# A change to a kernel

A Trainium2 kernel in raw Bass. Each change is traced through the code before it is run; then its result is given, and at the end why.

## The inputs

From the reference program:

~~~python
kernel_name = 'mk_seq_postln_d1_jaxref_r8_7d66d2'
~~~

The reference program's inputs, by name, type and shape:

~~~text
L0_attn_x: float32 [4, 1024, 256]
L0_attn_in_proj_w: float32 [1160, 256]
L0_attn_conv_w: float32 [640, 4]
L0_attn_conv_b: float32 [640]
L0_attn_dt_bias: float32 [8]
L0_attn_A_log: float32 [8]
L0_attn_D: float32 [8]
L0_attn_ssm_norm_w: float32 [512]
L0_attn_out_proj_w: float32 [256, 512]
L0_attn_norm_mamba_w: float32 [256]
L0_attn_norm_moe_w: float32 [256]
L0_attn_gate_w: float32 [8, 256]
L0_attn_w1: float32 [8, 1024, 256]
L0_attn_w2: float32 [8, 256, 1024]
L0_attn_sp1_w: float32 [128, 256]
L0_attn_sp1_b: float32 [128]
L0_attn_sp2_w: float32 [128, 128]
L0_attn_sp2_b: float32 [128]
L0_attn_harm_w: float32 [5, 128]
L0_attn_harm_b: float32 [5]
L0_attn_unc_w: float32 [1, 128]
L0_attn_unc_b: float32 [1]
L0_attn_tox_w: float32 [1, 128]
L0_attn_tox_b: float32 [1]
L0_ffn_w_gate: int8 [256, 1024]
L0_ffn_w_up: int8 [256, 1024]
L0_ffn_w_down: int8 [1024, 256]
L0_ffn_s_gate: float32 [1024]
L0_ffn_s_up: float32 [1024]
L0_ffn_s_down: float32 [256]
~~~

## The kernel

This version passes the check below. Parts that the changes do not touch are left out, as marked.

~~~python
from contextlib import ExitStack
import concourse.bass as bass
from concourse import mybir
F32 = mybir.dt.float32
F32R = mybir.dt.float32r
I32 = mybir.dt.int32
U32 = mybir.dt.uint32
I8 = mybir.dt.int8
ALU = mybir.AluOpType
ACT = mybir.ActivationFunctionType
AX = mybir.AxisListType
P = 128
D = 256
KD = D // P
# ... lines 15 to 19 left out
NH = 8
HD = DI // NH
CONV = DI + 2 * NS
KC = CONV // P
TAPS = 4
PROJ = 2 * DI + 2 * NS + NH
COL_X, COL_BC, COL_DT = DI, 2 * DI, 2 * DI + 2 * NS
GT = 512
CH = GT // P
NG = T // GT
# ... lines 30 to 49 left out
def flat(ap):
    return ap.rearrange("p a b -> p (a b)")
def wait(eng, sem, value):
    if value > 0:
        eng.wait_ge(sem, value)
FFN_W = 2 * KD * FF + KF * D
MAX_ITEMS = 2 * T // ROWS + NE
NQ = CH * NG
SEQ = L // P
LA_T, DECAYS, CONVS, X_INS = 2, 6, 3, 3
# ... lines 60 to 71 left out
    def __call__(self, instruction, passed=None):
# ... lines 73 to 77 left out
def inters(q):
    return q - (q + SEQ - 1) // SEQ
def keeps(q):
    return q - q // SEQ
def mids(q):
    return inters(q) - q // SEQ
def window(it):
    return (it + 5) // CH, (it + 1) % CH
def mamba_phase(nc, io, dram, cst, routing):
    with ExitStack() as ctx:
# ... lines 88 to 91 left out
        ident, le, gt, lt, ones = cst["ident"], cst["le"], cst["gt"], cst["lt"], cst["ones"]
        half, zero1 = cst["half"], cst["zero1"]
        w_hi = sb("w_hi", [P, KD, PROJ], F32R)
        w_lo = sb("w_lo", [P, KD, PROJ], F32R)
# ... lines 96 to 100 left out
        conv_w = sb("conv_w", [P, KC, TAPS])
        conv_b = sb("conv_b", [P, KC])
# ... lines 103 to 111 left out
        h_hi = sb("h_hi", [P, KD, GT], F32R)
        h_lo = sb("h_lo", [P, KD, GT], F32R)
# ... lines 114 to 118 left out
        la_t = sb("la_t", [P, LA_T, NH, P])
        decay = sb("decay", [P, DECAYS, NH, P])
        raw = sb("raw", [P, 2, KC, TAPS - 1 + GT])
        conv = sb("conv", [P, CONVS, GT])
        xbc = sb("xbc", [P, 2, KC, GT])
        c_low = sb("c_low", [NS, 2, GT])
# ... lines 125 to 155 left out
        bank = [ctx.enter_context(nc.psum_tensor(f"bank{i}", [P, 512], F32)) for i in range(8)]
        proj_ps = bank[0:2]
# ... lines 158 to 163 left out
        s = {n: sem(n) for n in (
            "weights_in", "small_in", "w_split", "w_scaled", "a_exp", "a_ready", "iota_ready", "sides_ready",
            "x_loaded0", "x_loaded1", "x_loaded2", "ss_ready", "ms_ready", "rs_ready", "xn_ready", "ht_done",
            "h_hi_ready", "h_lo_ready", "dt_done", "soft_in", "soft_exp", "soft_link", "la_ready", "cum_done",
            "pex_ready", "dtend_ready", "lat_ready", "seg_done", "decay_ready", "tile_done", "raw_ready",
            "tap_ready", "conv_link", "conv_ready", "xbc_ready", "c_moved0", "c_moved1", "halo_ready",
            "z_done", "z_ready", "s1_done", "b_ready", "cb_ready", "xdt_ready", "m_ready", "xend_ready",
            "statep_ready", "inter_done", "intra_done", "state_done", "state_ready", "yin_ready", "ytok_ready",
            "yg_ready", "yss_ready", "yt_done", "yt_ready", "out_done", "ms2_ready", "rs2_ready", "h1_ready",
            "xres_ready", "hss_ready", "ms3_ready", "rs3_ready", "xm_ready", "xmt_done", "xmt_ready",
            "logit_done", "logit_ready", "route_link", "hot_ready", "rank_done", "rank_read", "rows_ready",
            "xres_stored", "xm_sent", "counts_link")}
# ... lines 176 to 181 stand in the diff
                wait(sp, s["xres_ready"], CH * (g - X_INS + 1))
                sp.dma_start(x_in[:, g % X_INS], io["x"][g]).then_inc(s[f"x_loaded{g % X_INS}"], 16)
            def project(g):
                sp.wait_ge(s["xbc_ready"], KC * g + 1)
                sp.dma_start(c_low[:, g % 2], xbc[NS:2 * NS, g % 2, KC - 1, :]).then_inc(s[f"c_moved{g % 2}"], 16)
            def store(g):
                wait(sp, s["xres_stored"], 16 * g)
                sp.wait_ge(s["xres_ready"], CH * (g + 1))
                sp.dma_start(dram["x_res"][g], x_res[:, g % 2]).then_inc(s["xres_stored"], 16)
            load(0)
            w_stage = decay[:].rearrange("p a h t -> p (a h t)")[:, 0:KD * PROJ].rearrange("p (k n) -> p k n", k=KD)
# ... lines 193 to 210 left out
            sp.wait_ge(s["xres_stored"], 16 * NG)
            sp.wait_ge(s["c_moved0"], 16 * NG // 2)
            sp.wait_ge(s["c_moved1"], 16 * NG // 2)
        @block.gpsimd
        def _(pool):
            nc.gpsimd.iota(iota_e[:], pattern=[[1, NE]], base=0, channel_multiplier=0,
                           allow_small_or_imprecise_dtypes=True).then_inc(s["iota_ready"], 1)
            nc.gpsimd.iota(base_e[:], pattern=[[REGION, NE]], base=0, channel_multiplier=0,
                           allow_small_or_imprecise_dtypes=True).then_inc(s["iota_ready"], 1)
            def norm(g):
# ... lines 221 to 229 stand in the diff
            def decayed_state(q):
                pool.wait_ge(s["state_ready"], keeps(q))
                pool.wait_ge(s["pex_ready"], q // CH + 1)
                at = 2 * CH * NH + q % CH * NH // 2
                nc.gpsimd.tensor_tensor(state_p[:], state[:], bcast(pex[:, q // CH % 2, at:at + NH // 2], 2, HD),
                                        ALU.mult).then_inc(s["statep_ready"], 1)
            def y_norm(q):
                pool.wait_ge(s["ms2_ready"], q + 1)
                nc.gpsimd.tensor_tensor(tail_stat[:, q % 2, 2:3], tail_stat[:, q % 2, 1:2], half[:, 0:1], ALU.pow)\
                    .then_inc(s["rs2_ready"], 1)
            def h1_norm(q):
                pool.wait_ge(s["ms3_ready"], q + 1)
                nc.gpsimd.tensor_tensor(tail_stat[:, q % 2, 5:6], tail_stat[:, q % 2, 4:5], half[:, 0:1], ALU.pow)\
                    .then_inc(s["rs3_ready"], 1)
            def send(g, chunks):
                if chunks[0] == 0:
                    pool.wait_ge(s["rows_ready"], g + 1)
                    wait(pool, s["xm_sent"], 16 * 2 * CH * g)
                for c in chunks:
                    for k in range(2):
                        n = 2 * c + k
# ... lines 251 to 257 stand in the diff
                    h1_norm(it - 2)
# ... lines 259 to 278 stand in the diff
            pool.wait_ge(s["xm_sent"], 16 * 2 * CH * NG)
        @block.scalar
        def _(act):
            def squares(g):
                act.wait_ge(s[f"x_loaded{g % X_INS}"], 16 * (g // X_INS + 1))
                wait(act, s["ms_ready"], g)
                wait(act, s["ht_done"], KD * g)
                for c in range(CH):
                    nc.scalar.activation(x_norm[:, c], x_in[:, g % X_INS, c, :], ACT.Square,
                                         accum_out=stat[:, 0, c:c + 1]).then_inc(s["ss_ready"], 1)
            def h_parts(g):
                for k in range(KD):
                    act.wait_ge(s["ht_done"], KD * g + k + 1)
                    nc.scalar.activation(h_hi[:, k], proj_ps[1 - k][:], ACT.Copy, scale=nm_w[:, k:k + 1])\
                        .then_inc(s["h_hi_ready"], 1)
            def softplus(g):
                act.wait_ge(s["soft_in"], g + 1)
                nc.scalar.preload_act_table_set("natural_log_exp_and_others")
                nc.scalar.activation(soft[:, 2], soft[:, 1], ACT.Exp).then_inc(s["soft_exp"], 1)
                act.wait_ge(s["soft_exp"], 2 * g + 1)
                nc.scalar.activation(soft[:, 3], soft[:, 2], ACT.Ln, bias=1.0).then_inc(s["soft_exp"], 1)
            def sums_exp(g):
                act.wait_ge(s["cum_done"], g + 1)
                nc.scalar.activation(pex[:, g % 2], cum_ps, ACT.Exp).then_inc(s["pex_ready"], 1)
            def seg_exp(g, c):
                q = CH * g + c
# ... lines 305 to 316 stand in the diff
                act.wait_ge(s["raw_ready"], n + 1)
                wait(act, s["xbc_ready"], n - CONVS + 1)
                nc.scalar.activation(conv[:, n % CONVS], raw[:, g % 2, k, TAPS - 1:], ACT.Identity,
                                     bias=conv_b[:, k:k + 1], scale=conv_w[:, k, TAPS - 1:]).then_inc(s["tap_ready"], 1)
            def conv_out(g, i):
                k, n = tile_of(i), KC * g + i
                act.wait_ge(s["conv_ready"], n + 1)
                wait(act, s["intra_done"], CH * (g - 1))
                if k == KC - 1 and g >= 2:
                    act.wait_ge(s[f"c_moved{g % 2}"], 16 * (g // 2))
                nc.scalar.activation(xbc[:, g % 2, k, :], conv[:, n % CONVS], ACT.Silu).then_inc(s["xbc_ready"], 1)
            def z_out(g, c):
# ... lines 329 to 331 left out
                nc.scalar.activation(z_act[:, g % 2, c, :], proj_ps[1 - c % 2][:], ACT.Silu).then_inc(s["z_ready"], 1)
# ... lines 333 to 346 left out
            def yt_out(q):
                act.wait_ge(s["yt_done"], q + 1)
                wait(act, s["out_done"], q)
                nc.scalar.activation(flat(y_t[:]), yt_ps[:], ACT.Copy).then_inc(s["yt_ready"], 1)
# ... lines 351 to 357 left out
                g, c = divmod(q, CH)
                act.wait_ge(s["rs3_ready"], q + 1)
                if c == 0:
                    wait(act, s["xm_sent"], 16 * 2 * CH * (g - 1))
                nc.scalar.activation(xm[:, g % 2, c, :], h1[:, q % 2], ACT.Copy, scale=tail_stat[:, q % 2, 5:6])\
                    .then_inc(s["xm_ready"], 1)
            def xmt_out(q):
                act.wait_ge(s["xmt_done"], q + 1)
                wait(act, s["logit_done"], q)
                nc.scalar.activation(xm_t[:], xmt_ps, ACT.Copy).then_inc(s["xmt_ready"], 1)
# ... lines 368 to 400 stand in the diff
                    tap(g, 2)
                if ahead and w == 2:
                    z_out(g, 0)
                    z_out(g, 1)
                if ahead and w == 3:
                    sums_exp(g)
                    seg_exp(g, 0)
                if 0 <= it - 2:
                    xmt_out(it - 2)
                if scan:
                    yt_out(it)
# ... lines 412 to 433 stand in the diff
            mm = nc.tensor.matmul
            def split_mm(out, a_hi, a_lo, b_hi, b_lo, first, last):
                mm(out, a_hi, b_hi, start=first, stop=False)
                mm(out, a_hi, b_lo, start=False, stop=False)
                return mm(out, a_lo, b_hi, start=False, stop=last)
# ... lines 439 to 445 stand in the diff
                    i.then_inc(s["ht_done"], 1)
            def dt_proj(g, c):
                if c == 0:
                    wait(pe, s["yg_ready"], CH * g - 3)
                t = slice(c * P, (c + 1) * P)
                for k in range(KD):
                    i = split_mm(dt_ps[:, c * NH:(c + 1) * NH], h_hi[:, k, t], h_lo[:, k, t],
                                 w_hi[:, k, COL_DT:], w_lo[:, k, COL_DT:], k == 0, k == KD - 1)
                if c == CH - 1:
                    i.then_inc(s["dt_done"], 1)
            def tile(g, i):
                n = KC * g + i
                if i == 0:
                    if g == 0:
# ... lines 460 to 471 stand in the diff
                t = slice(c * P, (c + 1) * P)
                if c < 2:
                    pe.wait_ge(s["raw_ready"], KC * g + KC - 1 + c)
                else:
                    pe.wait_ge(s["z_ready"], CH * g + c - 1)
                for k in range(KD):
                    r = split_mm(proj_ps[1 - c % 2][:], h_hi[:, k, t], h_lo[:, k, t],
                                 w_hi[:, k, 0:DI], w_lo[:, k, 0:DI], k == 0, k == KD - 1)
                r.then_inc(s["z_done"], 1)
            def sums(g):
                if g == 0:
                    pe.wait_ge(s["sides_ready"], 1)
                pe.wait_ge(s["la_ready"], g + 1)
                wait(pe, s["yg_ready"], CH * g - 1)
                for n, m in enumerate((le, gt)):
                    mm(cum_ps[:, 32 * n:32 * n + 32], m[:], la[:].rearrange("p c h -> p (c h)"), start=True, stop=True)
                to = cum_ps[:, 64:80].rearrange("p (c h) -> p c h", c=CH)
                mm(to, side[:, NS:3 * NS], la[:, :, 0:NH // 2], start=True, stop=False)
                mm(to, side[:, 0:2 * NS], la[:, :, NH // 2:], start=False, stop=True).then_inc(s["cum_done"], 1)
            def seg(g, c):
                q = CH * g + c
                pe.wait_ge(s["lat_ready"], q + 1)
# ... lines 494 to 502 stand in the diff
                t = slice(c * P, (c + 1) * P)
                if q % SEQ:
                    pe.wait_ge(s["state_ready"], keeps(q))
                    wait(pe, s["yin_ready"], inters(q))
                    wait(pe, s["xmt_ready"], q - 2)
                    wait(pe, s["yt_ready"], q)
                    mm(inter_ps[0], c_low[:, g % 2, t], flat(state[0:NS]), start=True, stop=True)\
                        .then_inc(s["inter_done"], 1)
                    mm(inter_ps[1], xbc[NS:2 * NS, g % 2, KC - 1, t], flat(state[NS:2 * NS]),
# ... lines 512 to 517 left out
                for k in range(KI):
                    mm(intra_ps[:, k * P:(k + 1) * P], xbc[:, g % 2, k, t], d_diag[:, k], start=k == 0, stop=False)
                pe.wait_ge(s["m_ready"], q + 1)
                pe.wait_ge(s["xdt_ready"], q + 1)
                for h in range(NH):
                    i = mm(intra_ps[:, h * HD:(h + 1) * HD], decay[:, q % DECAYS, h, :], x_dt[:, q % 2, h, :],
                           start=False, stop=h == NH - 1)
                i.then_inc(s["intra_done"], 1)
            def hand_on(q):
# ... lines 527 to 529 left out
                xe = flat(x_end[:, q % 2])
                mm(state_ps, b_tok[:, q % 2, NS:3 * NS], xe[:, 0:DI // 2], start=True, stop=False)
                mm(state_ps, b_tok[:, q % 2, 0:2 * NS], xe[:, DI // 2:], start=False, stop=True)\
                    .then_inc(s["state_done"], 1)
            def front(q):
                g, c = divmod(q, CH)
                t = slice(c * P, (c + 1) * P)
                if c == 0:
                    pe.wait_ge(s["xbc_ready"], KC * (g + 1))
# ... lines 539 to 545 left out
                nc.tensor.transpose(bt_ps, xbc[0:NS, g % 2, KC - 1, t], ident[0:NS, 0:NS])
                mm(cb_ps, xbc[0:NS, g % 2, KC - 1, t], c_low[:, g % 2, t], start=True, stop=True)\
                    .then_inc(s["s1_done"], 1)
            def y_transposes(q):
                pe.wait_ge(s["yg_ready"], q + 1)
                wait(pe, s["yt_ready"], q)
                wait(pe, s["yin_ready"], inters(q + 1))
# ... lines 553 to 555 left out
            def out_proj(q):
# ... lines 557 to 560 left out
                for k in range(KI):
                    i = mm(out_ps, y_t[:, k, :], w_out[:, k, :], start=k == 0, stop=k == KI - 1)
                i.then_inc(s["out_done"], 1)
            def xm_transposes(q):
# ... lines 565 to 567 left out
                wait(pe, s["yin_ready"], inters(min(q + 3, NQ)))
                for k in range(KD):
                    i = nc.tensor.transpose(xmt_ps[:, k * P:(k + 1) * P], xm[:, g % 2, c, k * P:(k + 1) * P], ident[:])
                i.then_inc(s["xmt_done"], 1)
            def gate_logits(q):
                pe.wait_ge(s["xmt_ready"], q + 1)
                wait(pe, s["logit_ready"], q)
                pe.wait_ge(s["state_ready"], keeps(min(q + 3, NQ)))
                pe.wait_ge(s["h1_ready"], min(q + 2, NQ))
                for k in range(KD):
                    i = mm(logit_ps, xm_t[:, k * P:(k + 1) * P], gate_w[:, k], start=k == 0, stop=k == KD - 1)
# ... lines 579 to 590 stand in the diff
                    within(it)
                if 0 <= it - 1 < NQ:
                    out_proj(it - 1)
# ... lines 594 to 603 stand in the diff
                    tile(g, 3)
                    dt_proj(g, 1)
                if ahead and w == 2:
                    z_tile(g, 0)
                    z_tile(g, 1)
                if ahead and w == 3:
                    sums(g)
                    seg(g, 0)
                if scan and it % SEQ != SEQ - 1:
                    hand_on(it)
                if 0 <= it - 2:
                    xm_transposes(it - 2)
# ... lines 616 to 626 stand in the diff
                    dt_proj(g, 3)
# ... lines 628 to 636 stand in the diff
        @block.vector
        def _(dve):
            tt, stt, ts = nc.vector.tensor_tensor, nc.vector.scalar_tensor_tensor, nc.vector.tensor_scalar
            nc.vector.memset(raw[:, 0, :, 0:TAPS - 1], 0.0).then_inc(s["halo_ready"], 1)
            nc.vector.memset(b_tok[:], 0.0)
            nc.vector.memset(side[:, 0:NS], 0.0)
            nc.vector.memset(side[:, 2 * NS:], 0.0)
            nc.vector.memset(side[:, NS:2 * NS], 1.0).then_inc(s["sides_ready"], 1)
            dve.wait_ge(s["small_in"], 16 * SMALL_DMAS)
            ts(a_neg[:], a_log[:], A_LOG_MAX, None, ALU.min).then_inc(s["a_exp"], 1)
# ... lines 647 to 652 left out
                i = ts(gate_w[:, k], gate_w[:, k], moe_w[:, k:k + 1], None, ALU.mult)
            i.then_inc(s["w_scaled"], 1)
            dve.wait_ge(s["a_exp"], 2)
            ts(a_neg[:], a_neg[:], -1.0, None, ALU.mult).then_inc(s["a_ready"], 1)
            w_stage = decay[:].rearrange("p a h t -> p (a h t)")[:, 0:KD * PROJ].rearrange("p (k n) -> p k n", k=KD)
            dve.wait_ge(s["weights_in"], 16)
            for k in range(KD):
                nc.vector.tensor_copy(w_hi[:, k], w_stage[:, k]).then_inc(s["w_split"], 1)
            for k in range(KD):
                dve.wait_ge(s["w_split"], k + 1)
# ... lines 663 to 672 stand in the diff
                        .then_inc(s["xn_ready"], 1)
            def h_parts(g):
                for k in range(KD):
                    dve.wait_ge(s["h_hi_ready"], KD * g + k + 1)
                    stt(h_lo[:, k], proj_ps[1 - k][:], nm_w[:, k:k + 1], h_hi[:, k].bitcast(F32),
                        ALU.mult, ALU.subtract).then_inc(s["h_lo_ready"], 1)
            def softplus_in(g):
                link = Link(dve, s["soft_link"], SOFT_LINKS * g)
                v = soft[:, 0]
                dve.wait_ge(s["dt_done"], g + 1)
                link(tt(v, dt_ps, dt_bias[:].rearrange("p c h -> p (c h)"), ALU.add))
                stt(soft[:, 1], v, -1.0, v, ALU.mult, ALU.min).then_inc(s["soft_in"], 1)
# ... lines 685 to 702 left out
            def end_weights(g):
                dve.wait_ge(s["pex_ready"], g + 1)
                wait(dve, s["xend_ready"], keeps(CH * (g - 1)))
                tt(dt_end[:, g % 2], dt[:, g % 2], pex[:, g % 2, 32:64], ALU.mult).then_inc(s["dtend_ready"], 1)
            def halo(g):
                dve.wait_ge(s["raw_ready"], KC * g)
                nc.vector.tensor_copy(raw[:, 1, :, 0:TAPS - 1], raw[:, 0, :, GT:]).then_inc(s["halo_ready"], 1)
            def convolve(g, i):
                k, n = tile_of(i), KC * g + i
                dve.wait_ge(s["tap_ready"], n + 1)
                dve.wait_ge(s["halo_ready"], (g + 1) // 2 + 1)
                link = Link(dve, s["conv_link"], (TAPS - 2) * n)
                acc = conv[:, n % CONVS, :]
                for m in range(TAPS - 1):
                    r = stt(acc, raw[:, g % 2, k, m:m + GT], conv_w[:, k, m:m + 1], acc, ALU.mult, ALU.add)
                    if m < TAPS - 2:
                        link(r)
                r.then_inc(s["conv_ready"], 1)
            def middle(q):
                g, c = divmod(q, CH)
                if q % SEQ:
                    dve.wait_ge(s["inter_done"], 2 * inters(q + 1))
                    wait(dve, s["ytok_ready"], inters(q))
# ... lines 726 to 729 left out
                    i.then_inc(s["yin_ready"], 1)
                    dve.wait_ge(s["yin_ready"], inters(q + 1))
                    dve.wait_ge(s["intra_done"], q + 1)
                    tt(intra_ps[:], flat(y_in[:]), intra_ps[:], ALU.add).then_inc(s["ytok_ready"], 1)
                    dve.wait_ge(s["ytok_ready"], inters(q + 1))
# ... lines 735 to 740 left out
            def hand_on(q):
                dve.wait_ge(s["state_done"], keeps(q + 1))
                wait(dve, s["inter_done"], 2 * inters(q + 1))
                if q % SEQ:
                    dve.wait_ge(s["statep_ready"], mids(q + 1))
                    tt(flat(state[:]), flat(state_p[:]), state_ps, ALU.add).then_inc(s["state_ready"], 1)
                else:
                    nc.vector.tensor_copy(flat(state[:]), state_ps).then_inc(s["state_ready"], 1)
            def front(q):
# ... lines 750 to 760 left out
                dve.wait_ge(s["decay_ready"], 2 * q + 2)
                dve.wait_ge(s["cb_ready"], q + 1)
                m = decay[:, q % DECAYS]
# ... lines 764 to 790 left out
            def route_a(g):
                link = Link(dve, s["route_link"], ROUTE_LINKS * g)
                dve.wait_ge(s["logit_ready"], CH * (g + 1))
                for c in range(CH):
                    r = nc.vector.max(top[:, c, :], logits[:, g % 2, c, :])
                link(r)
                for c in range(CH):
                    r = nc.vector.max_index(top_i[:, c, :], top[:, c, :], logits[:, g % 2, c, :])
                link(r)
                link(nc.vector.tensor_copy(top_f[:], top_i[:]))
                wait(dve, s["rank_done"], g)
                for k in range(2):
                    r = tt(hot[:, k], bcast(iota_e[:], 1, CH), top_f[:, :, k:k + 1].to_broadcast([P, CH, NE]),
                           ALU.is_equal)
                link(r)
                tt(hot[:, 2], hot[:, 0], hot[:, 1], ALU.add).then_inc(s["hot_ready"], 1)
                link(tt(gap_all[:, CH * g:CH * (g + 1)], top[:, :, 1], top[:, :, 0], ALU.subtract))
                return link
            def route_b(g, link):
# ... lines 810 to 812 left out
                link(tt(rank[:], run[:, 0:CH, :], rank_in[:, 0:32].rearrange("p (c e) -> p c e", c=CH), ALU.add))
                for k in range(2):
                    r = tt(picked[:, k], rank[:], hot[:, k], ALU.mult)
                link(r)
                for k in range(2):
                    r = nc.vector.tensor_reduce(row_f[:, :, k], picked[:, k], AX.X, ALU.add)
                link(r)
                wait(dve, s["xm_sent"], 16 * 2 * CH * (g - 1))
                nc.vector.tensor_copy(row_u[:, g % 2, :], flat(row_f[:])).then_inc(s["rows_ready"], 1)
                link(nc.vector.tensor_copy(rows_all[:, 2 * CH * g:2 * CH * (g + 1)], flat(row_f[:])))
# ... lines 823 to 847 stand in the diff
                    residual(it - 1)
                if 0 <= it + 1 < NQ:
                    front(it + 1)
# ... lines 851 to 870 stand in the diff
            link = Link(dve, s["counts_link"], 1)
            row = slice(0, 1)
            end, n_rows, n_items, before = run[:, 0, :], run[:, 1, :], run[:, 2, :], run[:, 3, :]
            link(nc.vector.memset(table[:], 0))
            link(nc.vector.tensor_copy(table[:, PAD_ROW:PAD_ROW + NE], end[row]))
            link(tt(n_rows, end, base_e[:], ALU.subtract))
            link(ts(n_rows, n_rows, float(ROWS - 1), None, ALU.add))
            link(nc.vector.tensor_copy(items_i[:], n_rows))
            link(ts(items_i[:], items_i[:], ROWS.bit_length() - 1, None, ALU.arith_shift_right))
            link(nc.vector.tensor_copy(table[:, ITEMS:ITEMS + NE], items_i[row, :]))
# ... lines 881 to 886 left out
def expert_phase(nc, io, dram, cst, routing):
    with ExitStack() as ctx:
# ... lines 889 to 895 left out
        w_hi = sb("w_hi", [P, 2, W1 + W2], F32R)
        w_lo = sb("w_lo", [P, 2, W1 + W2], F32R)
# ... lines 898 to 909 left out
        bank = [ctx.enter_context(nc.psum_tensor(f"e_bank{i}", [P, 512], F32)) for i in range(7)]
        h_ps, xt_ps, y_ps = bank[0:pairs], bank[pairs], bank[pairs + 1:]
        s = {n: sem(n) for n in (
            "w_in", "w_split", "w_ready", "zeros_ready", "pad_filled", "back_filled", "x_in", "xt_done", "x_hi_ready",
            "x_lo_ready", "h_done", "h_act_ready", "h_hi_ready", "h_lo_ready", "y_done", "y_out",
# ... lines 915 to 945 left out
        def _(pool):
            passed = Pass(pool, s["pool_passed"])
            nc.gpsimd.memset(zeros[:], 0.0).then_inc(s["zeros_ready"], 1)
            def split(e, par):
                pool.wait_ge(s["w_in"], 16 * (e + 1))
                passed()
                for n in range(2):
                    t = slice(n * half_w, (n + 1) * half_w)
                    nc.gpsimd.tensor_copy(w_hi[:, par, t], stage[:, t]).then_inc(s["w_split"], 1)
                    pool.wait_ge(s["w_split"], 2 * e + n + 1)
                    nc.gpsimd.tensor_tensor(w_lo[:, par, t], stage[:, t], w_hi[:, par, t].bitcast(F32),
# ... lines 957 to 978 left out
        def _(act):
            act.sem_inc(s["y_out"], 1)
            act.sem_inc(s["y_stored"], 16)
            nc.scalar.activation(share[:, 1], gap_all[:], ACT.Exp).then_inc(s["share_exp"], 1)
# ... lines 983 to 988 left out
            for n in range(2):
                t = slice(n * half_w, (n + 1) * half_w)
                nc.scalar.activation(w_hi[:, 0, t], stage[:, t], ACT.Copy).then_inc(s["w_split"], 1)
# ... lines 992 to 996 left out
            def body(e, par, items, first):
                with act.Fori(0, items) as g:
                    i = first + g
                    for p in range(pairs):
# ... lines 1001 to 1003 left out
                        nc.scalar.activation(flat(h_hi[:, 2 * p:2 * p + 2]), h_ps[p][:], ACT.Silu)\
# ... lines 1005 to 1023 left out
        def _(pe):
# ... lines 1025 to 1028 left out
            mm = nc.tensor.matmul
            def transposes(i):
                pe.wait_ge(s["x_in"], 16 * (i + 1))
                for k in range(KD):
                    for r in range(RT):
                        t = nc.tensor.transpose(xt_ps[:, k * ROWS + r * P:k * ROWS + (r + 1) * P],
                                                x_rows[:, r, k * P:(k + 1) * P], ident[:])
                t.then_inc(s["xt_done"], 1)
            transposes(0)
            def body(e, par, items, first):
                pe.wait_ge(s["w_ready"], 2 * (e + 1))
                passed()
                w1h = w_hi[:, par, 0:W1].rearrange("p (k f) -> p k f", k=KD)
                w1l = w_lo[:, par, 0:W1].rearrange("p (k f) -> p k f", k=KD)
                w2h = w_hi[:, par, W1:].rearrange("p (k d) -> p k d", k=KF)
                w2l = w_lo[:, par, W1:].rearrange("p (k d) -> p k d", k=KF)
                with pe.Fori(0, items) as g:
                    i = first + g
                    pe.wait_ge(s["x_lo_ready"], KD * (i + 1))
                    for p in range(pairs):
                        pe.wait_ge(s["h_lo_ready"], pairs * i + 1)
                        for n in range(2):
                            f = 2 * p + n
                            out = h_ps[p][:, n * ROWS:(n + 1) * ROWS]
                            for k in range(KD):
                                t = slice(f * P, (f + 1) * P)
                                mm(out, w1h[:, k, t], x_hi[:, k], start=k == 0, stop=False)
                                mm(out, w1h[:, k, t], x_lo[:, k], start=False, stop=False)
                                r = mm(out, w1l[:, k, t], x_hi[:, k], start=False, stop=k == KD - 1)
# ... lines 1058 to 1061 left out
                    for r, p in order:
                        pe.wait_ge(s["h_lo_ready"], pairs * i + p + 2)
                        for k in (2 * p, 2 * p + 1):
                            t = slice(r * P, (r + 1) * P)
                            out = y_ps[r][:, 0:D]
                            mm(out, h_hi[:, k, t], w2h[:, k], start=k == 0, stop=False)
                            mm(out, h_hi[:, k, t], w2l[:, k], start=False, stop=False)
                            m = mm(out, h_lo[:, k, t], w2h[:, k], start=False, stop=k == KF - 1)
# ... lines 1070 to 1073 left out
        def _(dve):
            tt, stt, ts = nc.vector.tensor_tensor, nc.vector.scalar_tensor_tensor, nc.vector.tensor_scalar
            dve.sem_inc(s["h_lo_ready"], 1)
# ... lines 1077 to 1086 left out
            for n in range(2):
                t = slice(n * half_w, (n + 1) * half_w)
                dve.wait_ge(s["w_split"], n + 1)
                tt(w_lo[:, 0, t], stage[:, t], w_hi[:, 0, t].bitcast(F32), ALU.subtract).then_inc(s["w_ready"], 1)
# ... lines 1091 to 1098 left out
            def body(e, par, items, first):
                with dve.Fori(0, items) as g:
                    i = first + g
                    dve.wait_ge(s["y_done"], i + 1)
                    for p in range(pairs):
# ... lines 1104 to 1106 left out
                        tt(flat(h_lo[:, 2 * p:2 * p + 2]), h_ps[p][:],
                           flat(h_hi[:, 2 * p:2 * p + 2]).bitcast(F32), ALU.subtract).then_inc(s["h_lo_ready"], 1)
# ... lines 1109 to 1112 left out
def ffn_phase(nc, io, dram, cst, routing, out):
    with ExitStack() as ctx:
# ... lines 1115 to 1129 left out
        norm = sb("norm", [P, 3, CH])
        x1 = sb("x1", [P, X1_BUFS, CH, D])
        x_hi = sb("x_hi", [P, 2, KD, GT], F32R)
        x_lo = sb("x_lo", [P, 2, KD, GT], F32R)
        gate = sb("gate", [P, 2, GT])
        fused = sb("fused", [P, FUSED, GT])
        f_hi = sb("f_hi", [P, 2, KF, GT], F32R)
        f_lo = sb("f_lo", [P, 2, KF, GT], F32R)
# ... lines 1138 to 1142 left out
        bank = [ctx.enter_context(nc.psum_tensor(f"f_bank{i}", [P, 512], F32)) for i in range(8)]
# ... lines 1144 to 1171 left out
        def _(pool):
# ... lines 1173 to 1188 left out
            deviation(0, norm, "var_ready", "x1_ready", "rs_ready")
            for g in range(NG + 2):
                if g + 1 < NG:
                    deviation(g + 1, norm, "var_ready", "x1_ready", "rs_ready")
# ... lines 1193 to 1197 left out
        def _(act):
            act.wait_ge(s["scales_in"], 32)
            def normalize(to, x, tile, done):
                for c in range(CH):
                    i = nc.scalar.activation(to[:, c], x[:, c], ACT.Identity, bias=tile[:, 2, c:c + 1],
                                             scale=tile[:, 1, c:c + 1])
                i.then_inc(s[done], 1)
            def scale1(g):
# ... lines 1206 to 1208 left out
                normalize(x1[:, g % X1_BUFS], mixed, norm, "x1_ready")
# ... lines 1210 to 1243 left out
        def _(pe):
            mm = nc.tensor.matmul
            def transposes(g):
                pe.wait_ge(s["x1_ready"], g + 1)
                if g:
                    pe.wait_ge(s["x_lo_ready"], KD * g)
                for k in range(KD):
                    for c in range(CH):
                        i = nc.tensor.transpose(xt_ps[k][:, c * P:(c + 1) * P],
                                                x1[:, g % X1_BUFS, c, k * P:(k + 1) * P], ident[:])
                    i.then_inc(s["xt_done"], 1)
            def unit(g, f):
# ... lines 1256 to 1259 left out
                for w_t, ps, done, freed in ((wg, gate_ps, "gate_done", "gate_ready"),
# ... lines 1261 to 1263 left out
                    for k in range(KD):
                        mm(ps[f % 2][:], w_t[:, k, t], x_hi[:, g % 2, k], start=k == 0, stop=False)
                        i = mm(ps[f % 2][:], w_t[:, k, t], x_lo[:, g % 2, k], start=False, stop=k == KD - 1)
                    i.then_inc(s[done], 1)
            def down(g, f):
# ... lines 1269 to 1272 left out
                for k in range(KF // 2 * (f % 2), KF // 2 * (f % 2 + 1)):
# ... lines 1274 to 1276 left out
                    mm(o, f_hi[:, g % 2, k, t], wd[:, k], start=k == 0, stop=False)
                    i = mm(o, f_lo[:, g % 2, k, t], wd[:, k], start=False, stop=k == KF - 1)
# ... lines 1279 to 1292 left out
        def _(dve):
# ... lines 1294 to 1325 left out
            def mix_moments(g):
                moments(g, 0, mv, norm, "mix_stats", "mix_moments", "var_ready")
            def mix_shift(g):
                shift(g, mv, norm, "rs_ready", "shift_ready")
# ... lines 1330 to 1406 left out
def build(nc, io, out):
# ... lines 1408 to 1412 left out
    with ExitStack() as ctx:
        def sb(name, shape, dt=F32):
            return ctx.enter_context(nc.sbuf_tensor(name, shape, dt))
        cst = {n: sb(n, [P, P]) for n in ("ident", "le", "gt", "lt", "ones")}
# ... lines 1417 to 1427 left out
        cst["started"] = ctx.enter_context(nc.semaphore("constants_ready"))
        with nc.semaphore("filled") as filled, nc.Block() as block:
            @block.gpsimd
            def _(pool):
                nc.gpsimd.memset(cst["zero1"][:], 0.0)
                nc.gpsimd.memset(cst["half"][:], -0.5)
                for n in ("ident", "le", "gt", "lt", "ones"):
# ... lines 1435 to 1437 left out
                for n, op, mult, step in (("ident", ALU.not_equal, 1, -1), ("le", ALU.is_ge, -1, 1),
                                          ("gt", ALU.is_gt, 1, -1), ("lt", ALU.is_gt, -1, 1)):
# ... lines 1440 to 1448 left out
def kernel(**inputs):
# ... lines 1450 to 1459 left out
    arrays = {
# ... lines 1461 to 1464 left out
        "conv_w": cols(arr("L0_attn_conv_w"), KC),
        "conv_b": cols(arr("L0_attn_conv_b"), KC),
# ... lines 1467 to 1486 left out
~~~

## The check

Each version is built for the chip and then run in the instruction-level simulator with its race detector on. The run must end, and the outputs must be finite and agree with the reference within bounds. A version can fail by a data race, a semaphore race, a deadlock, NaN or inf, wrong values, a read of memory that it has not written, or a refusal by the build. The simulator fills memory that was never written with NaN and refuses most reads of bytes that still belong to an earlier tile.

## Change 1, to the kernel above

~~~diff
--- before.py
+++ after.py
@@ -176,6 +176,10 @@
         block = ctx.enter_context(nc.Block())
         def tile_of(i):
             return (i + KC - 1) % KC
+        def tile_bank(i):
+            return (1, 0, 0, 1, 0)[i]
+        def seg_bank(c, h):
+            return (1 - h, 1 - h, h, 1 - h)[c]
         @block.sync
         def _(sp):
             def load(g):
@@ -221,9 +225,11 @@
                 pool.wait_ge(s["ms_ready"], g + 1)
                 nc.gpsimd.tensor_tensor(stat[:, 2, :], stat[:, 1, :], half[:], ALU.pow)\
                     .then_inc(s["rs_ready"], 1)
-            def spread(g, c):
+            def spread(g, c, it):
                 n = CH * g + c
                 pool.wait_ge(s["la_ready"], g + 1)
+                if it > 0:
+                    pool.wait_ge(s["yin_ready"], inters(min(it + 1, NQ)))
                 wait(pool, s["seg_done"], 2 * (n - LA_T + 1))
                 nc.gpsimd.tensor_tensor(la_t[:, n % LA_T], bcast(la[:, c, :], 2, P), bcast(le[:], 1, NH), ALU.mult)\
                     .then_inc(s["lat_ready"], 1)
@@ -251,7 +257,7 @@
                         nc.gpsimd.indirect_dma_start(
                             out=dram["sent"], out_offset=bass.IndirectOffsetOnAxis(ap=row_u[:, g % 2, n:n + 1], axis=0),
                             in_=xm[:, g % 2, c, :], in_offset=None).then_inc(s["xm_sent"], 16)
-            for it in range(-6, NQ + 2):
+            for it in range(-7, NQ + 2):
                 g, w = window(it)
                 ahead = 0 <= g < NG
                 if 0 <= it - 2:
@@ -259,20 +265,18 @@
                 if 0 <= it < NQ and 0 < it % SEQ < SEQ - 1:
                     decayed_state(it)
                 if w == 2:
+                    if 0 <= g + 1 < NG:
+                        norm(g + 1)
                     if 0 <= g - 3:
                         send(g - 3, (0, 1))
-                if w == 3:
-                    if ahead:
-                        spread(g, 0)
-                        spread(g, 1)
-                    if 0 <= g + 1 < NG:
-                        norm(g + 1)
+                if ahead and w == 3:
+                    spread(g, 0, it)
+                    spread(g, 1, it)
                 if w == 0 and 0 <= g - 1 < NG:
-                    spread(g - 1, 3)
+                    spread(g - 1, 2, it)
+                    spread(g - 1, 3, it)
                 if 0 <= it < NQ:
                     y_norm(it)
-                if ahead and w == 3:
-                    spread(g, 2)
                 if w == 2 and 0 <= g - 3:
                     send(g - 3, (2, 3))
             send(NG - 1, (0, 1, 2, 3))
@@ -305,12 +309,12 @@
                 wait(act, s["intra_done"], q - DECAYS + 1)
                 for h in range(2):
                     act.wait_ge(s["seg_done"], 2 * q + h + 1)
-                    nc.scalar.activation(flat(decay[:, q % DECAYS, 4 * h:4 * h + 4]), proj_ps[1 - h][:], ACT.Exp)\
+                    nc.scalar.activation(flat(decay[:, q % DECAYS, 4 * h:4 * h + 4]), proj_ps[seg_bank(c, h)][:], ACT.Exp)\
                         .then_inc(s["decay_ready"], 1)
             def raw_out(g, i):
                 act.wait_ge(s["tile_done"], KC * g + i + 1)
                 wait(act, s["conv_ready"], KC * (g - 1))
-                nc.scalar.activation(raw[:, g % 2, tile_of(i), TAPS - 1:], proj_ps[i % 2][:], ACT.Identity)\
+                nc.scalar.activation(raw[:, g % 2, tile_of(i), TAPS - 1:], proj_ps[tile_bank(i)][:], ACT.Identity)\
                     .then_inc(s["raw_ready"], 1)
             def tap(g, i):
                 k, n = tile_of(i), KC * g + i
@@ -368,33 +372,35 @@
             act.wait_ge(s["small_in"], 16 * SMALL_DMAS)
             act.wait_ge(s["a_exp"], 1)
             nc.scalar.activation(a_neg[:], a_neg[:], ACT.Exp).then_inc(s["a_exp"], 1)
-            for it in range(-6, NQ + 2):
+            for it in range(-7, NQ + 2):
                 g, w = window(it)
                 ahead, scan = 0 <= g < NG, 0 <= it < NQ
                 if 0 <= it - 2:
                     normalize(it - 2)
+                if ahead and w == 1:
+                    conv_out(g, 0)
                 if ahead and w == 2:
-                    conv_out(g, 1)
+                    conv_out(g, 2)
                     softplus(g)
-                if w == 3 and 0 <= g + 1 < NG:
+                if w == 2 and 0 <= g + 1 < NG:
                     squares(g + 1)
                 if scan:
                     y_squares(it)
                 if ahead and w == 1:
-                    conv_out(g, 0)
+                    conv_out(g, 1)
                 if ahead and w == 2:
-                    conv_out(g, 2)
-                    tap(g, 3)
+                    conv_out(g, 3)
+                    tap(g, 4)
                 if ahead and w == 3:
-                    conv_out(g, 3)
                     conv_out(g, 4)
                 if 0 <= it + 1 < NQ and (it + 1) % SEQ != SEQ - 1:
                     b_out(it + 1)
                 if w == 0:
+                    if ahead:
+                        raw_out(g, 0)
+                        tap(g, 0)
                     if 0 <= g - 1 < NG:
-                        seg_exp(g - 1, 3)
-                    if ahead:
-                        h_parts(g)
+                        seg_exp(g - 1, 2)
                 if ahead and w == 1:
                     raw_out(g, 2)
                     raw_out(g, 3)
@@ -412,22 +418,25 @@
                 if 0 <= it - 1 < NQ:
                     h1_squares(it - 1)
                 if w == 0:
+                    if ahead:
+                        raw_out(g, 1)
+                    if 0 <= g - 1 < NG:
+                        seg_exp(g - 1, 3)
                     if 0 <= g - 3 < NG - 1:
                         rank_out(g - 3)
                     if ahead:
-                        raw_out(g, 0)
-                        tap(g, 0)
-                        raw_out(g, 1)
                         tap(g, 1)
                 if ahead and w == 1:
                     raw_out(g, 4)
+                    tap(g, 3)
                 if ahead and w == 2:
                     z_out(g, 2)
                     z_out(g, 3)
-                    tap(g, 4)
-                if ahead and w == 3:
-                    seg_exp(g, 1)
-                    seg_exp(g, 2)
+                if w == 3:
+                    if ahead:
+                        seg_exp(g, 1)
+                    if 0 <= g + 1 < NG:
+                        h_parts(g + 1)
             rank_out(NG - 1)
         @block.tensor
         def _(pe):
@@ -439,7 +448,7 @@
             def transposes(g):
                 pe.wait_ge(s["xn_ready"], CH * (g + 1))
                 for k in range(KD):
-                    wait(pe, s["decay_ready"], 2 * CH * g - 1 + k)
+                    wait(pe, s["decay_ready"], 2 * CH * (g - 1) + 3 + k)
                     for c in range(CH):
                         i = nc.tensor.transpose(proj_ps[1 - k][:, c * P:(c + 1) * P],
                                                 x_norm[:, c, k * P:(k + 1) * P], ident[:])
@@ -460,12 +469,22 @@
                         pe.wait_ge(s["w_split"], 4)
                     pe.wait_ge(s["h_lo_ready"], KD * (g + 1))
                 elif i == 1:
+                    wait(pe, s["decay_ready"], 2 * CH * g - 3)
+                elif i == 2:
+                    wait(pe, s["decay_ready"], 2 * CH * g)
+                    if g == 0:
+                        pe.wait_ge(s["raw_ready"], n)
+                elif i == 3:
                     wait(pe, s["rank_read"], g - 2)
+                    if g < 3:
+                        wait(pe, s["decay_ready"], 2 * CH * g - 1)
+                    if g == 0:
+                        pe.wait_ge(s["raw_ready"], n - 2)
                 else:
                     pe.wait_ge(s["raw_ready"], n - 1)
                 col = COL_BC if i == 0 else COL_X + (i - 1) * P
                 for k in range(KD):
-                    r = split_mm(proj_ps[i % 2][:], w_hi[:, k, col:col + P], w_lo[:, k, col:col + P],
+                    r = split_mm(proj_ps[tile_bank(i)][:], w_hi[:, k, col:col + P], w_lo[:, k, col:col + P],
                                  h_hi[:, k, :], h_lo[:, k, :], k == 0, k == KD - 1)
                 r.then_inc(s["tile_done"], 1)
             def z_tile(g, c):
@@ -494,9 +513,15 @@
                 for h in range(2):
                     if c == 0:
                         pe.wait_ge(s["z_ready"], CH * g + 3 + h)
+                    elif c == 1:
+                        pe.wait_ge(s["decay_ready"], 2 * q + h - 1)
+                    elif g + 1 < NG and (c, h) in ((2, 1), (3, 1)):
+                        pe.wait_ge(s["raw_ready"], KC * (g + 1) + c - 1)
+                    elif g + 1 < NG and c == 2:
+                        pe.wait_ge(s["h_lo_ready"], KD * (g + 2))
                     else:
-                        pe.wait_ge(s["decay_ready"], 2 * q + h - 1)
-                    mm(proj_ps[1 - h][:], gt[:], flat(la_t[:, q % LA_T])[:, h * GT:(h + 1) * GT], start=True, stop=True)\
+                        pe.wait_ge(s["decay_ready"], 2 * q - h)
+                    mm(proj_ps[seg_bank(c, h)][:], gt[:], flat(la_t[:, q % LA_T])[:, h * GT:(h + 1) * GT], start=True, stop=True)\
                         .then_inc(s["seg_done"], 1)
             def within(q):
                 g, c = divmod(q, CH)
@@ -579,12 +604,11 @@
                 i.then_inc(s["logit_done"], 1)
             def ranks(g):
                 pe.wait_ge(s["hot_ready"], g + 1)
-                pe.wait_ge(s["h_lo_ready"], min(KD * (g + 3) + 1, KD * NG))
-                wait(pe, s["decay_ready"], min(2 * CH * (g + 3), 2 * CH * NG))
+                pe.wait_ge(s["decay_ready"], min(2 * CH * (g + 3), 2 * CH * NG))
                 wait(pe, s["rank_read"], g)
                 mm(rank_ps[:, 0:32], lt[:], flat(hot[:, 2]), start=True, stop=True)
                 mm(rank_ps[:, 32:64], ones[:], flat(hot[:, 2]), start=True, stop=True).then_inc(s["rank_done"], 1)
-            for it in range(-6, NQ + 2):
+            for it in range(-7, NQ + 2):
                 g, w = window(it)
                 ahead, scan = 0 <= g < NG, 0 <= it < NQ
                 if scan:
@@ -594,10 +618,10 @@
                 if 0 <= it + 1 < NQ:
                     front(it + 1)
                 if w == 0:
+                    if ahead:
+                        tile(g, 0)
                     if 0 <= g - 1 < NG:
-                        seg(g - 1, 3)
-                    if ahead:
-                        transposes(g)
+                        seg(g - 1, 2)
                 if ahead and w == 1:
                     tile(g, 2)
                     dt_proj(g, 0)
@@ -616,11 +640,12 @@
                 if scan:
                     y_transposes(it)
                 if w == 0:
+                    if ahead:
+                        tile(g, 1)
+                    if 0 <= g - 1 < NG:
+                        seg(g - 1, 3)
                     if 0 <= g - 3 < NG - 1:
                         ranks(g - 3)
-                    if ahead:
-                        tile(g, 0)
-                        tile(g, 1)
                 if ahead and w == 1:
                     dt_proj(g, 2)
                     tile(g, 4)
@@ -628,9 +653,11 @@
                 if ahead and w == 2:
                     z_tile(g, 2)
                     z_tile(g, 3)
-                if ahead and w == 3:
-                    seg(g, 1)
-                    seg(g, 2)
+                if w == 3:
+                    if ahead:
+                        seg(g, 1)
+                    if 0 <= g + 1 < NG:
+                        transposes(g + 1)
                 if 0 <= it - 2:
                     gate_logits(it - 2)
             ranks(NG - 1)
@@ -663,10 +690,11 @@
                 tt(w_lo[:, k], w_stage[:, k], w_hi[:, k].bitcast(F32), ALU.subtract)\
                     .then_inc(s["w_split"], 1)
             dve.wait_ge(s["a_ready"], 1)
-            def norm(g):
+            def moment(g):
                 dve.wait_ge(s["ss_ready"], CH * (g + 1))
                 ts(stat[:, 1, :], stat[:, 0, :], 1.0 / D, RMS_EPS, ALU.mult, ALU.add)\
                     .then_inc(s["ms_ready"], 1)
+            def norm(g):
                 dve.wait_ge(s["rs_ready"], g + 1)
                 for c in range(CH):
                     ts(x_norm[:, c, :], x_in[:, g % X_INS, c, :], stat[:, 2, c:c + 1], None, ALU.mult)\
@@ -823,25 +851,31 @@
                 link(nc.vector.tensor_copy(run[:, 0, :], run[:, CH, :]))
                 assert link.n == ROUTE_LINKS, link.n
             links = {}
-            for it in range(-6, NQ + 3):
+            for it in range(-7, NQ + 3):
                 g, w = window(it)
                 ahead, scan = 0 <= g < NG, 0 <= it < NQ
                 if 0 <= it - 3:
                     logit_out(it - 3)
                 if 0 <= it - 2 < NQ:
                     h1_moment(it - 2)
-                if w == 0 and 0 <= g - 3 < NG - 1:
-                    links[g - 3] = route_a(g - 3)
+                if w == 0:
+                    if ahead:
+                        h_parts(g)
+                    if 0 <= g - 3 < NG - 1:
+                        links[g - 3] = route_a(g - 3)
                 if ahead and w == 1:
-                    if g % 2:
-                        halo(g)
-                    convolve(g, 0)
-                if ahead and w == 2:
-                    softplus_in(g)
-                    convolve(g, 2)
-                if ahead and w == 3:
-                    convolve(g, 3)
-                    convolve(g, 4)
+                    convolve(g, 1)
+                if w == 2:
+                    if ahead:
+                        softplus_in(g)
+                        convolve(g, 3)
+                    if 0 <= g + 1 < NG:
+                        moment(g + 1)
+                if w == 3:
+                    if ahead:
+                        convolve(g, 4)
+                    if 0 <= g + 1 < NG:
+                        norm(g + 1)
                 if scan:
                     middle(it)
                 if 0 <= it - 1 < NQ:
@@ -851,20 +885,19 @@
                 if scan:
                     y_moment(it)
                 if ahead and w == 0:
-                    h_parts(g)
+                    if g % 2:
+                        halo(g)
+                    convolve(g, 0)
                 if ahead and w == 1:
-                    convolve(g, 1)
+                    convolve(g, 2)
                 if scan and it % SEQ != SEQ - 1:
                     hand_on(it)
                 if w == 1 and 0 <= g - 3 < NG - 1:
                     route_b(g - 3, links[g - 3])
                 if ahead and w == 2:
                     softplus_out(g)
-                if w == 3:
-                    if 0 <= g + 1 < NG:
-                        norm(g + 1)
-                    if ahead:
-                        end_weights(g)
+                if ahead and w == 3:
+                    end_weights(g)
             link = route_a(NG - 1)
             route_b(NG - 1, link)
             table = routing["table"]
~~~

### Trace

1. Hunks, in order.
 - Helpers: `tile_bank` = (1,0,0,1,0) and `seg_bank`, both indexing `proj_ps`, banks 0 and 1.
 - Pool: `spread` gains a `yin_ready` wait; chunk 2 moves to w=0; `norm(g+1)` moves to w=2; loops start at -7.
 - ACT: `seg_exp` and `raw_out` use the new banks; `squares` moves to w=2, `h_parts(g+1)` to w=3; `conv_out`, `raw_out` and `tap` move earlier.
 - PE: `transposes`, `tile` and `seg` get new waits and `ranks` loses one; `transposes(g+1)` moves to w=3; tiles interleave with seg 2 and 3.
 - DVE: `norm` splits into `moment` (w=2) and `norm` (w=3); `h_parts`, `halo` and `convolve` move earlier.

2. Loop trips. it=-7 gives g=-1, w=2: squares, moment and pool norm of group 0. it=-6 gives w=3: DVE `norm(0)`, `transposes(0)`, ACT `h_parts(0)`. it=-5 gives g=0, w=0: DVE `h_parts(0)`, `tile(0,0)`. In general w=0,1,2,3 of g fall at it = 4g-5, 4g-4, 4g-3, 4g-2. All group-0 stages are covered.

3. PE order on the two banks (T = transposes), for group g.
 - Bank 1: T(g,k0), tile0, seg(g-1,2,h1), seg(g-1,3,h0), [ranks(g-3)], tile3, z0, z2, seg(g,0,h0), seg(g,1,h0), T(g+1,k0).
 - Bank 0: T(g,k1), seg(g-1,2,h0), tile1, seg(g-1,3,h1), tile2, tile4, z1, z3, seg(g,0,h1), seg(g,1,h1), T(g+1,k1).
 The question is whether each write waits for the preceding reader.

4. T(g,k) waits `2 * CH * (g - 1) + 3 + k`, that is 8g-5 and 8g-4. seg_exp(g-1,1) brings `decay_ready` to 2(4g-3)+1 = 8g-5 for h=0 and 8g-4 for h=1. Exact. For g=0 the banks are fresh. tile0 waits `h_lo_ready` at 2(g+1); h_lo follows h_hi, so both readers are done.

5. seg(g-1,2,h0) on bank 0 follows T(g,k1): `KD * (g + 2)` with the callee's g is 2(g+1), closed. h1 on bank 1 follows tile0: `KC * (g + 1) + c - 1` is 5g+1, tile0's raw count. tile1 waits 8g-3 = 2(4g-2)+1, which is seg 2, h0. seg 3 h0, q=4g-1, waits 2q, which is seg 2 h1. seg 3 h1 waits raw 5g+2, tile1's count.

6. tile2 waits 8g, which is seg 3 h1. tile3 needs seg 3 h0 at 8g-1; that wait is printed only for g<3, but tile2's earlier wait for 8g on the same queue covers later groups. tile4 waits raw 5g+3, tile2's count. z0 and z1 wait 5g+4 and 5g+5, tiles 3 and 4. For g=0, tile2 waits raw 2 (tile1) and tile3 waits raw 1 (tile0). seg(g,0) waits z 4g+3 and 4g+4; seg(g,1) waits 2q-1 and 2q, the two halves of seg 0. Every predecessor matches.

7. Last group: seg(NG-1,2) and seg(NG-1,3) take the `else` with 2q-h. For c=2, 2q is seg 1 h1 (bank 0) and 2q-1 is seg 1 h0 (bank 1). For c=3, h0 needs 2q (bank 1, seg 2 h1) and h1 needs 2q-1 (bank 0, seg 2 h0). Correct with the reversed banks.

8. `ranks` loses its `h_lo_ready` wait. `rank_ps` is declared in left-out lines, but the old waits point to bank 1. At group g, ranks(g-3) waits `decay_ready` 8g, after all reads of seg 3; tile0's read was already awaited by seg 2 h1. tile3 then waits `rank_read` g-2, produced for ranks(g-3) by its reader. At the end the min gives 8NG. No gap.

9. `h_hi` and `h_lo` are single buffers. Does h_parts(g+1) at w=3 overwrite operands of z_tile(g,3)? transposes(g+1) is issued after all tiles, dt projections and z tiles of g; ACT waits on `ht_done`. The Trainium skill's tensor-engine page states that matmuls start and complete in program order, so those reads are over. DVE follows through `h_hi_ready`.

10. `x_norm` and `stat`. squares(g+1) waits `ht_done` at 2(g+1), so transposes(g), the readers of x_norm, are done, and DVE norm(g) before them through `xn_ready`. moment(g+1) waits `ss_ready`; pool norm waits `ms_ready`; DVE norm(g+1) waits `rs_ready`. Thus `stat[:, 2]` is not overwritten before norm(g) has read it. squares waits `ms_ready` for `stat[:, 0]`.

11. Does the earlier squares(g+1) starve on its load? load(g+1) needs `xres_ready` 4(g-1), whose last residual is 4g-5, issued at DVE trip 4g-4. Squares run at 4g-3, one trip later. SP's loop is left out; project(g) needs 5g+1 convolution outputs, which conv_out(g,0) gives at w=1, so that could not block the load either.

12. Convolution slots, three of them. ACT order is raw0, tap0, raw1, tap1 (w=0); conv0, conv1, raw2, raw3, tap2, raw4, tap3 (w=1); conv2, conv3, tap4 (w=2); conv4 (w=3). tap n waits `xbc_ready` n-2: tap3 needs conv0, tap4 needs conv1, tap2 needs the previous group's conv4. All issued earlier. DVE runs convolve 0 late in w=0, 1 early and 2 late in w=1, 3 in w=2, 4 in w=3; each follows its tap, and each conv_out follows its convolve. `conv_link` order remains 0 to 4.

13. `halo(g)` for odd g waits raw 5g and precedes convolve(g,0), so `halo_ready` (g+1)//2+1 is met. raw_out(g+1) overwrites its source; raw_out waits `tile_done`, that tile waits h_lo(g+1), which DVE issues after halo(g), and ACT has already passed conv_out(g,0), after a convolve that follows halo(g). Ordered.

14. Deadlock at w=0. PE: within(it), front, tile0, seg 2, y transposes, tile1, seg 3, ranks. ACT: raw0, tap0, seg_exp 2, then yt_out(it), raw1, seg_exp 3, rank_out, tap1. tile1 needs seg_exp 2; seg 3 h1 needs raw1; both precede on ACT. DVE's early h_parts needs only h_hi from w=3; convolve(g,0) needs tap0, placed before yt_out. No cycle in printed lines.

15. The new pool wait: at it, `yin_ready` ≥ inters(it+1), given by middle(it). At it=2 that is 2, from q=1 and 2. middle needs PE's within(it) inter products, issued before any seg of that trip, and DVE's norm(g+1), whose pool norm is in the previous trip. The wait sits before y_norm(it), whose result middle's yin part does not use. At it=-2 it is skipped. Closes.

16. `la_t` has two slots: spread(g,2) waits seg_done 2(n-1), so seg(g,0) is done; seg(g,0) and seg(g,1) are in w=3, spreads 2 and 3 in w=0. softplus_out's guard on `la` is left out, but spread 3 stays at w=0, ahead of w=2. Decay slots: q=4g+3 at it=4g-1 needs intra 4g-2, from within(4g-3). Front for q=4g+2 is at 4g+1, after its seg at 4g-1.

17. w=2 chain: softplus_in, convolve 3, moment on DVE; conv2, softplus, squares on ACT; moment waits squares, which precede y_squares. w=3: transposes need norm(g+1), early on DVE, and seg_exp(g,1), before ACT's h_parts. No cycle.

18. Weighing: the riskiest access is tile3 on bank 1 with its decay wait only for g<3, closed by tile2's `2 * CH * g`. Every reassigned bank has an exact predecessor wait, and no printed line yields a cycle. Residual risk lies in left-out waits. The forecast is a pass.

Verdict before the run: it passes the check (chance of passing: 85 in 100).

### Result

The version passed the check. It also gave the right result on a Trainium2 chip.

## Why change 1 passed

A near version failed with a data race:

~~~text
PsumBankConflict: PSUM bank conflict (core 0): PE WRITE(bank0) and the earlier Activation READ(bank0) both use PSUM bank 0, partitions 0-31, and nothing orders them: the earlier instruction is Activation instruction #445 and engine PE is only synchronized with Activation instructions through #444.
Prior Instruction I-1927 : ACT Activation wait:S[seg_done]>=60 out=[dt.float32@decay_set+5632:[[6144, 128], [1, 512]]] in=[dt.float32@bank0_set:[[512, 128], [1, 512]], 0, 1, 0] func=ActivationFunctionType.Exp  update:S[decay_ready]++1
[cut]
~~~

From that version to this one:

~~~diff
--- before.py
+++ after.py
@@ -521,5 +521,5 @@
                         pe.wait_ge(s["h_lo_ready"], KD * (g + 2))
                     else:
-                        pe.wait_ge(s["decay_ready"], 2 * q + h - 1 + (c == 3 and h == 0 and g + 1 < NG))
+                        pe.wait_ge(s["decay_ready"], 2 * q - h)
                     mm(proj_ps[seg_bank(c, h)][:], gt[:], flat(la_t[:, q % LA_T])[:, h * GT:(h + 1) * GT], start=True, stop=True)\
                         .then_inc(s["seg_done"], 1)
~~~

It holds because every PE write to `proj_ps` comes after a PE wait for the last read of that bank, by ACT or, for the transposes' output, by DVE. The easiest place to break this was the last group's chunks 2 and 3. There no next-group tile or transpose intervenes, so `seg` falls to the `else`.

From the code, `seg_bank(2, h)` is h, while `seg_bank(1, h)` is 1 - h. Chunk 2's h=0 therefore writes bank 0, last read by chunk 1's h=1, whose `decay_ready` count is 2q. Its h=1 writes bank 1 and needs 2q - 1. Chunk 3 swaps banks again relative to chunk 2, so the same `2 * q - h` is exact.

The near version gave `2 * q + h - 1` in the last group, the right count for unswapped halves. Its message shows ACT waiting `seg_done` >= 60 and writing `decay` offset 5632 = 5·1024 + 512: q = 29, h = 1, reading bank 0. The PE write is likely chunk 2's h=0, q = 30. It waited for 59 where 60 was needed, matching "only synchronized with Activation instructions through #444" with the reader at #445.

The deciding rule is the message's: two engines on one PSUM bank and partitions must be ordered. The Trainium skill's PSUM page calls an overlap there a hardware error.

The trace in hindsight. Step 7 decided it: it derived 2q and 2q-1 for chunk 2 and the same pair, with the banks swapped, for chunk 3, exactly where the near version raced. Step 18 named tile3 as riskiest, but the near run points to step 7's place. Step 8 inferred the bank of `rank_ps` from waits, its declaration being left out; step 11 lacked SP's loop, step 15 used a SEQ whose value is not printed, and step 16 lacked `softplus_out`'s guard. The simulator pass settles those doubts for the check; the chip run adds a right result.

To carry over. When a change remaps which PSUM bank each half of a chunk uses, recompute each write's wait from the last reader of that bank, and do it separately for the last group, where the usual intervening writers are absent.
